# A change to a kernel

A Trainium2 kernel in raw Bass. Each change is traced through the code before it is run; then its result is given, and at the end why.

## The inputs

The reference program's inputs, by name, type and shape:

~~~text
x: float32 [8, 128, 256]
ctx_2048: float32 [8, 128, 256]
mask_BxS2_bk0: bool [8, 128]
g_xattn: float32 [2]
g_ffn: float32 [2]
L0_ffn_gate_w: float32 [256, 8]
L0_ffn_gate_b: float32 [8]
L0_ffn_w1: float32 [8, 256, 1024]
L0_ffn_b1: float32 [8, 1024]
L0_ffn_w2: float32 [8, 1024, 256]
L0_ffn_b2: float32 [8, 256]
L1_ffn_gate_w: float32 [64, 256]
L1_ffn_experts_w1: float32 [64, 176, 256]
L1_ffn_experts_w2: float32 [64, 256, 176]
L1_ffn_shared_gate_up: float32 [704, 256]
L1_ffn_shared_down: float32 [256, 352]
~~~

## The kernel

This version passes the check below. Parts that the changes do not touch are left out, as marked.

~~~python
import concourse.bass as bass
from concourse import mybir
from contextlib import ExitStack
F32 = mybir.dt.float32
F32R = mybir.dt.float32r
U8 = mybir.dt.uint8
ALU = mybir.AluOpType
ACT = mybir.ActivationFunctionType
AX_X = mybir.AxisListType.X
P = 128
B, S, D = 8, 128, 256
KD = D // P
TOK = B * S
HALF = TOK // 2
PAIRS = B // 2
E0, F0, TOP0 = 8, 1024, 2
E1, I1, TOP1, SH1 = 64, 176, 6, 352
EPS = 1e-5
NEG = -1e30
ROUNDS = 8
CH0 = F0 // P
EPR0 = E0 // ROUNDS
EPR1 = E1 // ROUNDS
# ... lines 24 to 29 stand in the diff
LAST = STEPS0 + STEPSH + STEPS1
WB_SH = CH0 * ROUNDS
WB1 = WB_SH + 2 * SHC
CREDIT = 2
def loads_before(layer, slot):
# ... lines 35 to 43 stand in the diff
        def sem(name):
            return stack.enter_context(nc.semaphore(name))
        xs = sb("xs", [P, B, D])
        xn = sb("xn", [P, B, D])
        xn_t = sb("xn_t", [P, KD, TOK])
        xt_hi = sb("xt_hi", [P, KD, TOK], F32R)
        xt_lo = sb("xt_lo", [P, KD, TOK], F32R)
        ctx_sb = sb("ctx_sb", [P, B, D])
        ctx_tsb = sb("ctx_tsb", [P, B, KD, S])
        mask_sb = sb("mask_sb", [P, B, S], U8)
# ... lines 54 to 60 left out
        row_inv = sb("row_inv", [P, B])
        row_gain = sb("row_gain", [P, B])
        stats = sb("stats", [P, B, 6])
        mean_var = sb("mean_var", [P, B, 2])
        std = sb("std", [P, B])
        rstd = sb("rstd", [P, B])
        gate_sb = [sb("gate0_sb", [P, KD, E0]), sb("gate1_sb", [P, KD, E1])]
        gate_b_sb = sb("gate_b_sb", [P, E0])
# ... lines 69 to 108 stand in the diff
        xn_turned, xn_t_ready, xt_hi_ready, xt_lo_ready = (sem(n) for n in ("xn_turned", "xn_t_ready", "xt_hi_ready", "xt_lo_ready"))
# ... lines 110 to 170 stand in the diff
            sp.wait_ge(stored, 16 * PAIRS)
        @block.gpsimd
        def _(pool):
            pool.memset(zero[:], 0.0).then_inc(const_ready, 1)
            pool.memset(ident[:], 0.0).then_inc(const_ready, 1)
            pool.wait_ge(const_ready, 2)
            pool.affine_select(out=ident[:], in_=ident[:], compare_op=ALU.not_equal, fill=1.0, base=0,
                               pattern=[[-1, P]], channel_multiplier=1).then_inc(const_ready, 1)
            pool.memset(scratch[:, 0:1], 0.0).then_inc(act_done, CREDIT)
            pool.memset(scratch[:, 1:2], 0.0).then_inc(mult_done, CREDIT)
            pool.memset(scratch[:, 2:3], 0.0).then_inc(down_done, CREDIT)
            pool.memset(scratch[:, 3:4], 0.0).then_inc(lo_done, CREDIT)
            def split(t, loads, block_no, free_after):
                pool.wait_ge(w_in[t], 16 * loads)
                if free_after is not None:
                    pool.wait_ge(down_done, free_after)
                pool.tensor_tensor(w_hi[:, t, :], stage[:, t, :], zero[:].broadcast_to([P, 2 * D]), ALU.add).then_inc(split_hi, 1)
                pool.wait_ge(split_hi, block_no + 1)
                pool.tensor_tensor(w_lo[:, t, :], stage[:, t, :], w_hi[:, t, :].bitcast(F32), ALU.subtract
# ... lines 190 to 203 stand in the diff
                    free = after_step(2 * ((ROUNDS - 1) * CH0 + t) + 1)
                else:
                    free = None
                split(t, loads_before(1, t) + 1, WB1 + t, free)
            with pool.Fori(1, ROUNDS) as i:
                for t in range(CH1):
                    split(t, i + (loads_before(1, t) + 1), i * CH1 + (WB1 + t),
                          (i - 1) * (2 * CH1) + after_step(BASE1 + 2 * t + 1))
        @block.tensor
        def _(pe):
            def turn_norm(n):
                for q in range(PAIRS):
                    for b in (2 * q, 2 * q + 1):
                        pe.wait_ge(xn_ready, (0, 1, 3)[n] * B + b + 1)
                        for k in range(KD):
                            m = nc.tensor.transpose(ps_t[q][:, k * 2 * S + (b % 2) * S:k * 2 * S + (b % 2 + 1) * S],
                                                    xn[:, b, k * P:(k + 1) * P], ident[:])
# ... lines 221 to 226 left out
            def up(dst, t, half, first_col):
                for k in range(KD):
                    m = three(dst, (w_hi, w_lo), lambda w: w[:, t, first_col + k * P:first_col + (k + 1) * P],
                              (xt_hi, xt_lo), lambda v: v[:, k, half * HALF:(half + 1) * HALF], k == 0, k == KD - 1)
                return m
            def down(t, half, start, stop):
                for d in range(KD):
                    m = three(ps_o[2 * d + half][:], (w_hi, w_lo), lambda w: w[:, t, D + d * P:D + (d + 1) * P],
                              (hid_hi, hid_lo), lambda v: v[:, half, :], start, stop)
                m.then_inc(down_done, 1)
            def up_step(half, t, step, block_no):
                if half == 0:
# ... lines 239 to 248 stand in the diff
                wbase = 0 if layer == 0 else WB1
                steps = 2 * chunks
                for s in range(steps):
                    ahead = s + 2
                    wrap = ahead >= steps
                    t, half = (ahead % steps) // 2, s % 2
                    if not (last and wrap):
# ... lines 256 to 290 stand in the diff
                pe.wait_ge(score1_ready, b + 1)
                for k in range(KD):
                    m = nc.tensor.matmul(ps_o[b // 2][:, (b % 2) * D:(b % 2 + 1) * D], ctx_tsb[:, b, k, :],
                                         score1[:, b % 2, k * D:(k + 1) * D], start=(k == 0), stop=(k == KD - 1))
                m.then_inc(read1_ready, 1)
            def turn_output(layer):
                pe.wait_ge(y_ready_act, 2 * (layer + 1))
                pe.wait_ge(y_ready_dve, 2 * (layer + 1))
                for b in range(B):
                    for d in range(KD):
                        m = nc.tensor.transpose(ps_t[b // 2][:, (b % 2) * D + d * P:(b % 2) * D + (d + 1) * P],
                                                y_t[:, d, b * S:(b + 1) * S], ident[:])
# ... lines 303 to 306 left out
            pe.wait_ge(ctx_t_in, 16)
            for b in range(B):
                pe.wait_ge(xn_t_ready, b // 2 + 1)
                for k in range(KD):
                    m = nc.tensor.matmul(ps_o[b // 4][:, (b % 4) * S:(b % 4 + 1) * S], xn_t[:, k, b * S:(b + 1) * S],
# ... lines 312 to 314 left out
            for b in range(B):
                pe.wait_ge(probs_ready, b + 1)
                m = nc.tensor.transpose(ps_o[2 + b // 4][:, (b % 4) * S:(b % 4 + 1) * S], probs[:, b, :], ident[:])
                if b % 4 == 3:
                    m.then_inc(probs_turned, 1)
            pe.wait_ge(ctx_in, 16)
            for b in range(B):
                pe.wait_ge(probs_t_ready, b // 4 + 1)
# ... lines 323 to 337 stand in the diff
                pe.wait_ge(xn_ready, 2 * B + b + 1)
                if b >= 4:
                    pe.wait_ge(score1_ready, b - 3)
                for k in range(KD):
                    m = nc.tensor.matmul(ps_t[b % 4][:, k * D:(k + 1) * D], xn[:, b, k * P:(k + 1) * P],
                                         ctx_sb[:, b, :], start=True, stop=True)
                m.then_inc(score1_done, 1)
                if b >= 1:
# ... lines 346 to 394 stand in the diff
                    nc.scalar.activation(y_t[:, 0, half * HALF:(half + 1) * HALF], ps_o[half][:], ACT.Copy,
                                         scale=tanh_g[:, 2 + layer:3 + layer]).then_inc(y_ready_act, 1)
            act.dma_start(mask_sb[:], mask.partition_broadcast(P)).then_inc(small_in, 16)
            act.dma_start(gains[:, 0:2], g_xattn.partition_broadcast(P)).then_inc(small_in, 16)
            act.dma_start(gains[:, 2:4], g_ffn.partition_broadcast(P)).then_inc(small_in, 16)
            root(0)
            act.wait_ge(small_in, 16 * 8)
            nc.scalar.activation(tanh_g[:], gains[:], ACT.Tanh).then_inc(gains_ready, 1)
            take_turned(0)
            for b in range(B):
                act.wait_ge(max_ready, b // 4 + 1)
                nc.scalar.activation(probs[:, b, :], masked[:, b, :], ACT.Exp, bias=neg_max[:, b:b + 1],
                                     scale=float(D) ** -0.5, accum_out=row_sum[:, b:b + 1]).then_inc(probs_ready, 1)
            for g in range(2):
                act.wait_ge(probs_turned, g + 1)
                nc.scalar.activation(probs_t[:, 4 * g:4 * g + 4, :].rearrange("p b s -> p (b s)"), ps_o[2 + g][:],
# ... lines 411 to 420 stand in the diff
                for s in range(2 * CH0):
                    step(s % 2, i * (2 * CH0) + s, ACT.Gelu_apprx_tanh, b1_round[:, s // 2:s // 2 + 1])
            outputs(0)
            root(2)
            for b in range(B):
                act.wait_ge(score1_done, b + 1)
                if b >= 2:
                    act.wait_ge(read1_ready, b - 1)
                nc.scalar.activation(score1[:, b % 2, :], ps_t[b % 4][:], ACT.Sigmoid, scale=float(S) ** -0.5
# ... lines 430 to 438 stand in the diff
            outputs(1)
        @block.vector
        def _(dve):
            count = [0]
            def link(ins):
                count[0] += 1
# ... lines 445 to 480 stand in the diff
                else:
# ... lines 482 to 524 stand in the diff
                    nc.vector.tensor_scalar(y_t[:, 1, half * HALF:(half + 1) * HALF], ps_o[2 + half][:],
                                            tanh_g[:, 2 + layer:3 + layer], None, ALU.mult).then_inc(y_ready_dve, 1)
                for q in range(PAIRS):
                    dve.wait_ge(y_turned, PAIRS * layer + q + 1)
                    pair = xs[:, 2 * q:2 * q + 2, :].rearrange("p b d -> p (b d)")
                    m = nc.vector.tensor_tensor(pair, ps_t[q][:], pair, ALU.add)
                    m.then_inc(out_ready, 1)
                dve.wait_ge(out_ready, PAIRS * (layer + 1))
            nc.vector.memset(masked, NEG)
            nc.vector.memset(pext[0][:], -1.0)
# ... lines 535 to 544 stand in the diff
                dve.wait_ge(score0_ready, g + 1)
                part = masked[:, 4 * g:4 * g + 4, :]
                link(nc.vector.copy_predicated(part, mask_sb[:, 4 * g:4 * g + 4, :],
                                               ps_o[g][:].rearrange("p (b s) -> p b s", b=4)))
                link(nc.vector.tensor_reduce(row_max[:, 4 * g:4 * g + 4], part, AX_X, ALU.max))
                nc.vector.tensor_scalar(neg_max[:, 4 * g:4 * g + 4], row_max[:, 4 * g:4 * g + 4], -float(D) ** -0.5, None,
                                        ALU.mult).then_inc(max_ready, 1)
            dve.wait_ge(probs_ready, B)
            link(nc.vector.reciprocal(row_inv[:], row_sum[:]))
            dve.wait_ge(gains_ready, 1)
            link(nc.vector.scalar_tensor_tensor(row_gain[:], row_inv[:], tanh_g[:, 0:1], valid_u8[:], ALU.mult, ALU.mult))
            for b in range(B):
                dve.wait_ge(read0_ready, 2 * (b // 2) + 2)
                m = nc.vector.scalar_tensor_tensor(xs[:, b, :], ps_t[b // 2][:, (b % 2) * D:(b % 2 + 1) * D],
# ... lines 559 to 570 stand in the diff
                dve.wait_ge(read1_ready, 2 * (b // 2) + 2)
                m = nc.vector.scalar_tensor_tensor(xs[:, b, :], ps_o[b // 2][:, (b % 2) * D:(b % 2 + 1) * D],
# ... lines 573 to 586 stand in the diff
    import concourse.bacc as bacc
    from concourse.bass_utils import run_bass_kernel_spmd
    a = {k: np.ascontiguousarray(v) for k, v in inputs.items()}
    def up_layout(rows):
        return rows.reshape(-1, P, KD, P).transpose(0, 3, 2, 1).reshape(-1, P, D)
    def padded(rows):
# ... lines 593 to 600 stand in the diff
        "ctx_t": a["ctx_2048"].reshape(B, S, KD, P).transpose(3, 0, 2, 1),
        "mask": a["mask_BxS2_bk0"],
        "g_xattn": a["g_xattn"],
        "g_ffn": a["g_ffn"],
        "gate0": a["L0_ffn_gate_w"].reshape(KD, P, E0).transpose(1, 0, 2),
        "gate0_b": a["L0_ffn_gate_b"],
        "w0": np.concatenate([up_layout(a["L0_ffn_w1"].transpose(0, 2, 1).reshape(E0 * F0, D)),
                              a["L0_ffn_w2"].reshape(-1, P, D)], axis=2),
        "b1": a["L0_ffn_b1"].reshape(-1, P).T,
        "b2": a["L0_ffn_b2"],
        "gate1": a["L1_ffn_gate_w"].reshape(E1, KD, P).transpose(2, 1, 0),
        "w1": np.concatenate([up_layout(a["L1_ffn_experts_w1"].reshape(E1 * I1, D)),
# ... lines 613 to 619 stand in the diff
    for name, v in arrays.items():
        arrays[name] = v = np.ascontiguousarray(v)
        args[name] = nc.dram_tensor(f"in_{name}", v.shape, mybir.dt.from_np(v.dtype), kind="ExternalInput").ap()
    out = nc.dram_tensor("out_x", (B, S, D), F32, kind="ExternalOutput").ap()
    flamingo_kernel(nc, **args, out=out)
    r = run_bass_kernel_spmd(nc, [{f"in_{k}": v for k, v in arrays.items()}], core_ids=[0])
    return r.results[0]["out_x"]
~~~

## The check

Each version is built for the chip and then run in the instruction-level simulator with its race detector on. The run must end, and the outputs must be finite and agree with the reference within bounds. A version can fail by a data race, a semaphore race, a deadlock, NaN or inf, wrong values, a read of memory that it has not written, or a refusal by the build. The simulator fills memory that was never written with NaN and refuses most reads of bytes that still belong to an earlier tile.

## Change 1, to the kernel above

~~~diff
--- before.py
+++ after.py
@@ -24,6 +24,9 @@
 CH1 = EPR1 * I1 // P
 SHC = -(-SH1 // P)
 SLOTS = CH1
+CSLOTS = 4
+SPAN0 = CH0 // 2
+COMB_AT = 3
 STEPS0, STEPSH, STEPS1 = 2 * CH0 * ROUNDS, 2 * SHC, 2 * CH1 * ROUNDS
 BASE_SH = STEPS0
 BASE1 = STEPS0 + STEPSH
@@ -35,9 +38,19 @@
     if layer == 0:
         return 0
     return (ROUNDS if slot < CH0 else 0) + (1 if slot < 2 * SHC else 0)
+def pieces(t):
+    found, row = [], t * P
+    while row < (t + 1) * P:
+        expert = row // I1
+        end = min((expert + 1) * I1, (t + 1) * P)
+        found.append((expert, row - t * P, end - t * P))
+        row = end
+    return found
+def spread_loads(slot, chunks):
+    return sum(len(pieces(t)) for t in range(chunks) if t % CSLOTS == slot)
 def flamingo_kernel(nc, x, ctx, ctx_t, mask, g_xattn, g_ffn, gate0, gate0_b, w0, b1, b2,
-                    gate1, w1, w_shared, sel_rows, out):
-    comb_rows = nc.dram_tensor("comb_rows", (2, 2, E1, TOK), F32).ap()
+                    gate1, w1, w_shared, out):
+    comb_rows = nc.dram_tensor("comb_rows", (2, E1, TOK), F32).ap()
     with ExitStack() as stack:
         def sb(name, shape, dt=F32):
             return stack.enter_context(nc.sbuf_tensor(name, shape, dt))
@@ -69,40 +82,34 @@
         b1_sb = sb("b1_sb", [P, WB_SH])
         b1_round = sb("b1_round", [P, CH0])
         b2_sb = sb("b2_sb", [E0, D])
-        sel_f = sb("sel_f", [2 * EPR1, CH1, P])
-        sel = sb("sel", [2 * EPR1, CH1, P], F32R)
-        ones_f = sb("ones_f", [2, P])
-        ones2 = sb("ones2", [2, P], F32R)
         stage = sb("stage", [P, SLOTS, 2 * D])
         w_hi = sb("w_hi", [P, SLOTS, 2 * D], F32R)
         w_lo = sb("w_lo", [P, SLOTS, 2 * D], F32R)
-        act_out = sb("act_out", [P, 2, HALF])
-        hid = sb("hid", [P, 2, HALF])
         hid_hi = sb("hid_hi", [P, 2, HALF], F32R)
         hid_lo = sb("hid_lo", [P, 2, HALF], F32R)
         y_t = sb("y_t", [P, KD, TOK])
         masked = y_t[:, 0, :].rearrange("p (b s) -> p b s", b=B)
         probs = y_t[:, 1, :].rearrange("p (b s) -> p b s", b=B)
-        probs_t = hid[:].rearrange("p h (b s) -> p (h b) s", s=S)
-        score1 = act_out
+        shared_act = y_t[:, 0, :].rearrange("p (h t) -> p h t", h=2)
+        shared_hid = y_t[:, 1, :].rearrange("p (h t) -> p h t", h=2)
+        probs_t = sb("probs_t", [P, B, S])
+        score1 = sb("score1", [P, 2, 2 * D])
         logit = sb("logit", [P, B * E1])
         expo = sb("expo", [P, B * E1])
         pext = [sb("pext0", [P, B, E0 + 8 - TOP0]), sb("pext1", [P, B, E1 + 8 - TOP1])]
         prep = [sb("prep0", [P, B, E0 + 8 - TOP0]), sb("prep1", [P, B, E1 + 8 - TOP1])]
         top8 = sb("top8", [P, B, 8])
         comb = sb("comb", [P, B, E1])
-        comb_t = sb("comb_t", [E0, TOK])
-        comb_hi = sb("comb_hi", [E1, TOK], F32R)
-        comb_lo = sb("comb_lo", [E1, TOK], F32R)
-        comb_next = sb("comb_next", [2 * EPR1, TOK])
-        comb_cur = sb("comb_cur", [2 * EPR1, TOK], F32R)
+        comb_t = sb("comb_t", [E1, TOK])
+        comb_b = sb("comb_b", [P, CSLOTS, TOK])
         zero = sb("zero", [P, 1])
         scratch = sb("scratch", [P, 4])
         ps_h = [stack.enter_context(nc.psum_tensor(f"ps_h{i}", [P, HALF], F32)) for i in range(2)]
-        ps_c = [stack.enter_context(nc.psum_tensor(f"ps_c{i}", [P, HALF], F32)) for i in range(2)]
+        ps_a = [stack.enter_context(nc.psum_tensor(f"ps_a{i}", [P, HALF], F32)) for i in range(2)]
         ps_o = [stack.enter_context(nc.psum_tensor(f"ps_o{i}", [P, HALF], F32)) for i in range(4)]
-        ps_t = ps_h + ps_c
-        x_in, ctx_in, ctx_t_in, small_in, sel_in = (sem(n) for n in ("x_in", "ctx_in", "ctx_t_in", "small_in", "sel_in"))
+        ps_t = ps_h + ps_a
+        x_in = [sem(f"x_in{q}") for q in range(PAIRS)]
+        ctx_in, ctx_t_in, small_in = (sem(n) for n in ("ctx_in", "ctx_t_in", "small_in"))
         const_ready = sem("const_ready")
         vec = sem("vec")
         gains_ready, var_ready, std_ready, xn_ready = (sem(n) for n in ("gains_ready", "var_ready", "std_ready", "xn_ready"))
@@ -110,61 +117,82 @@
         score0_ready, max_ready, probs_ready, probs_turned, probs_t_ready, read0_ready = (
             sem(n) for n in ("score0_ready", "max_ready", "probs_ready", "probs_turned", "probs_t_ready", "read0_ready"))
         score1_done, score1_ready, read1_ready, read1_used = (sem(n) for n in ("score1_done", "score1_ready", "read1_ready", "read1_used"))
-        logits_done, shifted_ready, expo_ready, comb_ready, comb_turned, comb_t_ready, comb_split, comb_out = (
-            sem(n) for n in ("logits_done", "shifted_ready", "expo_ready", "comb_ready", "comb_turned", "comb_t_ready", "comb_split", "comb_out"))
+        logits_done, shifted_ready, expo_ready, comb_ready, comb_turned, comb_t_ready, comb_out = (
+            sem(n) for n in ("logits_done", "shifted_ready", "expo_ready", "comb_ready", "comb_turned", "comb_t_ready", "comb_out"))
         w_in = [sem(f"w_in{t}") for t in range(SLOTS)]
-        w_split, comb_in, comb_copied = sem("w_split"), sem("comb_in"), sem("comb_copied")
-        up_done, sel_done, act_done, mult_done, hi_done, lo_done, down_done = (
-            sem(n) for n in ("up_done", "sel_done", "act_done", "mult_done", "hi_done", "lo_done", "down_done"))
+        w_split = sem("w_split")
+        comb_in = [sem(f"comb_in{c}") for c in range(CSLOTS)]
+        up_done, linear_done, act_done, mult_done, hi_done, lo_done, down_done = (
+            sem(n) for n in ("up_done", "linear_done", "act_done", "mult_done", "hi_done", "lo_done", "down_done"))
         y_ready_act, y_ready_dve, y_turned, out_ready, stored = (
             sem(n) for n in ("y_ready_act", "y_ready_dve", "y_turned", "out_ready", "stored"))
         split_hi, bias_ready = sem("split_hi"), sem("bias_ready")
         block = stack.enter_context(nc.Block())
         @block.sync
         def _(sp):
-            for q in range(4):
-                sp.dma_start(xs[:, 2 * q:2 * q + 2, :], x[2 * q:2 * q + 2].rearrange("b s d -> s b d")).then_inc(x_in, 16)
+            for q in range(PAIRS):
+                sp.dma_start(xs[:, 2 * q:2 * q + 2, :], x[2 * q:2 * q + 2].rearrange("b s d -> s b d")).then_inc(x_in[q], 16)
             sp.dma_start(ctx_tsb[:], ctx_t).then_inc(ctx_t_in, 16)
             sp.dma_start(ctx_sb[:], ctx.rearrange("b s d -> s b d")).then_inc(ctx_in, 16)
             for dst, src in ((gate_sb[0][:], gate0), (gate_sb[1][:], gate1), (gate_b_sb[:], gate0_b.partition_broadcast(P)),
                              (b1_sb[:], b1), (b2_sb[:], b2)):
                 sp.dma_start(dst, src).then_inc(small_in, 16)
-            sp.dma_start(sel_f[:], sel_rows).then_inc(sel_in, 16)
-            def load_weights(source, layer, i, t, block_no):
-                if block_no is not None:
-                    sp.wait_ge(w_split, block_no + 1)
-                sp.dma_start(stage[:, t, :], source[i, t]).then_inc(w_in[t], 16)
-            def load_comb(layer, n, source_round, epr):
-                if n is not None:
-                    sp.wait_ge(comb_copied, n)
-                for half in range(2):
-                    sp.dma_start(comb_next[half * epr:(half + 1) * epr, :],
-                                 comb_rows[layer, half].rearrange("(r e) t -> r e t", e=epr)[source_round]
-                                 ).then_inc(comb_in, 16)
+            def load_weights(block, t, split_no):
+                if split_no is not None:
+                    sp.wait_ge(w_split, split_no)
+                sp.dma_start(stage[:, t, :], block).then_inc(w_in[t], 16)
+            def spread0(i, part, steps_done):
+                if steps_done is not None:
+                    sp.wait_ge(mult_done, steps_done)
+                sp.dma_start(comb_b[:, part, :], comb_rows[0, i].partition_broadcast(P)).then_inc(comb_in[part], 16)
+            def spread1(i, t, steps_done):
+                if steps_done is not None:
+                    sp.wait_ge(mult_done, steps_done)
+                for expert, first, end in pieces(t):
+                    sp.dma_start(comb_b[first:end, t % CSLOTS, :],
+                                 comb_rows1[i, expert].partition_broadcast(end - first)).then_inc(comb_in[t % CSLOTS], 16)
+            def round0(i, first, last):
+                for t in range(CH0):
+                    if t % SPAN0 == 0:
+                        spread0(i, t // SPAN0, None if first else
+                                (i - 1) * (2 * CH0) + (2 * (t + SPAN0) + CREDIT))
+                    if not last:
+                        load_weights(w0_v[i + 1, t], t, i * CH0 + (t + 1))
+                    elif t < 2 * SHC:
+                        load_weights(w_shared[t], t, i * CH0 + (t + 1))
+                    else:
+                        load_weights(w1_v[0, t], t, i * CH0 + (t + 1))
+            def round1(i, first, last):
+                for t in range(CH1):
+                    if t >= CSLOTS:
+                        free = i * (2 * CH1) + (BASE1 + 2 * (t - CSLOTS + 1) + CREDIT)
+                    elif first:
+                        free = STEPS0 + CREDIT
+                    else:
+                        before = max(u for u in range(CH1) if u % CSLOTS == t)
+                        free = (i - 1) * (2 * CH1) + (BASE1 + 2 * (before + 1) + CREDIT)
+                    spread1(i, t, free)
+                    if not last:
+                        load_weights(w1_v[i + 1, t], t, i * CH1 + (WB1 + t + 1))
             w0_v = w0.rearrange("(i t) p n -> i t p n", t=CH0)
             w1_v = w1.rearrange("(i t) p n -> i t p n", t=CH1)
+            comb_rows1 = comb_rows[1].rearrange("(i e) t -> i e t", e=EPR1)
             for t in range(CH0):
-                load_weights(w0_v, 0, 0, t, None)
+                load_weights(w0_v[0, t], t, None)
+            for t in range(CH0, CH1):
+                load_weights(w1_v[0, t], t, None)
+            sp.wait_ge(comb_out, 16)
+            round0(0, True, False)
+            with sp.Fori(1, ROUNDS - 1) as i:
+                round0(i, False, False)
+            round0(ROUNDS - 1, False, True)
+            for t in range(2 * SHC):
+                load_weights(w1_v[0, t], t, WB_SH + t + 1)
             sp.wait_ge(comb_out, 32)
-            load_comb(0, None, 0, EPR0)
-            with sp.Fori(1, ROUNDS) as i:
-                for t in range(CH0):
-                    load_weights(w0_v, 0, i, t, (i - 1) * CH0 + t)
-                    if t == 0:
-                        load_comb(0, i, i, EPR0)
-            for j in range(2 * SHC):
-                sp.wait_ge(w_split, (ROUNDS - 1) * CH0 + j + 1)
-                sp.dma_start(stage[:, j, :], w_shared[j]).then_inc(w_in[j], 16)
-            for t in list(range(2 * SHC, CH1)) + list(range(2 * SHC)):
-                before = WB_SH + t if t < 2 * SHC else ((ROUNDS - 1) * CH0 + t if t < CH0 else None)
-                load_weights(w1_v, 1, 0, t, before)
-            sp.wait_ge(comb_out, 64)
-            load_comb(1, ROUNDS, 0, EPR1)
-            with sp.Fori(1, ROUNDS) as i:
-                for t in range(CH1):
-                    load_weights(w1_v, 1, i, t, (i - 1) * CH1 + t + WB1)
-                    if t == 0:
-                        load_comb(1, i + ROUNDS, i, EPR1)
+            round1(0, True, False)
+            with sp.Fori(1, ROUNDS - 1) as i:
+                round1(i, False, False)
+            round1(ROUNDS - 1, False, True)
             for q in range(PAIRS):
                 sp.wait_ge(out_ready, PAIRS + q + 1)
                 sp.dma_start(out[2 * q:2 * q + 2].rearrange("b s d -> s b d"), xs[:, 2 * q:2 * q + 2, :]).then_inc(stored, 16)
@@ -190,14 +218,22 @@
                                    ).then_inc(w_split, 1)
             def after_step(step):
                 return step + 1 + CREDIT
+            def lower_half(n):
+                for q in range(PAIRS):
+                    pool.wait_ge(xt_hi_ready, PAIRS * n + q + 1)
+                    cols = slice(q * 2 * S, (q + 1) * 2 * S)
+                    pool.tensor_tensor(xt_lo[:, :, cols], xn_t[:, :, cols], xt_hi[:, :, cols].bitcast(F32),
+                                       ALU.subtract).then_inc(xt_lo_ready, 1)
             for t in range(CH0):
                 split(t, 1, t, None)
+            lower_half(0)
             with pool.Fori(1, ROUNDS) as i:
                 for t in range(CH0):
                     split(t, i + 1, i * CH0 + t, (i - 1) * (2 * CH0) + after_step(2 * t + 1))
             for j in range(2 * SHC):
                 split(j, ROUNDS + 1, WB_SH + j, after_step(2 * ((ROUNDS - 1) * CH0 + j) + 1))
-            for n, t in enumerate(range(CH1)):
+            lower_half(1)
+            for t in range(CH1):
                 if t < 2 * SHC:
                     free = after_step(BASE_SH + 2 * (t % SHC) + 1)
                 elif t < CH0:
@@ -239,10 +275,6 @@
                     pe.wait_ge(w_split, block_no + 1)
                 pe.wait_ge(act_done, step + 1)
                 up(ps_h[half][:], t, half, 0).then_inc(up_done, 1)
-            def select(half, lhs, rounds_copied, rows):
-                pe.wait_ge(comb_copied, rounds_copied)
-                nc.tensor.matmul(ps_c[half][:], lhs, comb_cur[0:rows, half * HALF:(half + 1) * HALF],
-                                 start=True, stop=True).then_inc(sel_done, 1)
             def round_steps(layer, i, last):
                 chunks = CH0 if layer == 0 else CH1
                 base = 0 if layer == 0 else BASE1
@@ -256,35 +288,24 @@
                         up_step(half, t, i * steps + (base + ahead), i * chunks + (wbase + ahead // 2))
                     pe.wait_ge(lo_done, i * steps + (base + s + 1 + CREDIT))
                     down(s // 2, half, False, last and s >= steps - 2)
-                    if last and wrap:
-                        continue
-                    if layer == 1:
-                        select(half, sel[:, t, :], i + (ROUNDS + 1 + (1 if wrap else 0)), 2 * EPR1)
-                    elif t == 0:
-                        select(half, ones2[:], i + 2, 2 * EPR0)
             def rounds(layer):
-                base, wbase = (0, 0) if layer == 0 else (BASE1, WB1)
-                for half in range(2):
-                    up_step(half, 0, base + half, wbase)
-                    if layer == 0:
-                        select(half, ones2[:], 1, 2 * EPR0)
-                    else:
-                        select(half, sel[:, 0, :], ROUNDS + 1, 2 * EPR1)
                 with pe.Fori(0, ROUNDS - 1) as i:
                     round_steps(layer, i, False)
                 round_steps(layer, ROUNDS - 1, True)
-            def router(layer):
+            def logits(layer, bank):
                 experts = (E0, E1)[layer]
                 for b in range(B):
                     pe.wait_ge(xn_t_ready, PAIRS * (layer + 1) + b // 2 + 1)
                     for k in range(KD):
-                        m = nc.tensor.matmul(ps_o[0][:, b * experts:(b + 1) * experts],
+                        m = nc.tensor.matmul(bank[:, b * experts:(b + 1) * experts],
                                              xn_t[:, k, b * S:(b + 1) * S], gate_sb[layer][:, k, :],
                                              start=(k == 0), stop=(k == KD - 1))
                 m.then_inc(logits_done, 1)
+            def turn_comb(layer, banks):
+                experts = (E0, E1)[layer]
                 pe.wait_ge(comb_ready, layer + 1)
                 for b in range(B):
-                    m = nc.tensor.transpose(ps_o[1 + b // 4][0:experts, (b % 4) * S:(b % 4 + 1) * S],
+                    m = nc.tensor.transpose(banks[b // 4][0:experts, (b % 4) * S:(b % 4 + 1) * S],
                                             comb[:, b, 0:experts], ident[:])
                 m.then_inc(comb_turned, 1)
             def read1(b):
@@ -323,15 +344,16 @@
                 nc.tensor.matmul(ps_t[b // 2][:, (b % 2) * D:(b % 2 + 1) * D], probs_t[:, b, :], ctx_sb[:, b, :],
                                  start=True, stop=True).then_inc(read0_ready, 1)
             turn_norm(1)
-            router(0)
+            logits(0, ps_o[0])
+            for half in range(2):
+                pe.wait_ge(xt_lo_ready, 2 * half + 2)
+                up_step(half, 0, half, 0)
+            turn_comb(0, ps_o[1:3])
             pe.wait_ge(comb_t_ready, 2)
-            pe.wait_ge(comb_split, 1)
             for d in range(KD):
                 for half in range(2):
                     nc.tensor.matmul(ps_o[2 * d + half][:], b2_sb[:, d * P:(d + 1) * P],
-                                     comb_t[:, half * HALF:(half + 1) * HALF], start=True, stop=False)
-            pe.wait_ge(xt_hi_ready, PAIRS)
-            pe.wait_ge(xt_lo_ready, PAIRS)
+                                     comb_t[0:E0, half * HALF:(half + 1) * HALF], start=True, stop=False)
             rounds(0)
             turn_output(0)
             for b in range(B):
@@ -346,49 +368,73 @@
                     read1(b - 1)
             read1(B - 1)
             turn_norm(2)
-            router(1)
-            pe.wait_ge(comb_split, 2)
-            pe.wait_ge(xt_hi_ready, 2 * PAIRS)
-            pe.wait_ge(xt_lo_ready, 2 * PAIRS)
-            for s in range(STEPSH + 2):
-                if s < STEPSH:
-                    up_step(s % 2, s // 2, BASE_SH + s, WB_SH + SHC + s // 2)
-                if s >= 2:
-                    pe.wait_ge(lo_done, BASE_SH + s - 1 + CREDIT)
-                    down((s - 2) // 2, s % 2, s < 4, False)
-                if s < STEPSH:
-                    up(ps_c[s % 2][:], SHC + s // 2, s % 2, 0).then_inc(sel_done, 1)
+            logits(1, ps_a[0])
+            for s in range(STEPSH):
+                if s < 2:
+                    pe.wait_ge(xt_lo_ready, PAIRS + 2 * s + 2)
+                if s % 2 == 0:
+                    pe.wait_ge(w_split, WB_SH + s // 2 + 1)
+                pe.wait_ge(act_done, BASE_SH + s + CREDIT)
+                up(ps_h[0][:], s // 2, s % 2, 0).then_inc(up_done, 1)
+                if s % 2 == 0:
+                    pe.wait_ge(w_split, WB_SH + SHC + s // 2 + 1)
+                pe.wait_ge(mult_done, BASE_SH + s + CREDIT)
+                up(ps_h[1][:], SHC + s // 2, s % 2, 0).then_inc(linear_done, 1)
+                if s >= 1:
+                    pe.wait_ge(lo_done, BASE_SH + s + CREDIT)
+                    down((s - 1) // 2, (s - 1) % 2, s < 3, False)
+                if s == COMB_AT:
+                    turn_comb(1, ps_a)
+            pe.wait_ge(act_done, BASE1 + CREDIT)
+            up_step(0, 0, BASE1, WB1)
+            pe.wait_ge(mult_done, BASE1 + CREDIT)
+            up_step(1, 0, BASE1 + 1, WB1)
+            pe.wait_ge(lo_done, BASE1 + CREDIT)
+            down(SHC - 1, 1, False, False)
             rounds(1)
             turn_output(1)
         @block.scalar
         def _(act):
             def root(n):
-                act.wait_ge(var_ready, n + 1)
-                nc.scalar.activation(std[:], mean_var[:, :, 1], ACT.Sqrt).then_inc(std_ready, 1)
+                for g in range(2):
+                    act.wait_ge(var_ready, 2 * n + g + 1)
+                    nc.scalar.activation(std[:, 4 * g:4 * g + 4], mean_var[:, 4 * g:4 * g + 4, 1], ACT.Sqrt
+                                         ).then_inc(std_ready, 1)
             def take_turned(n):
                 for q in range(PAIRS):
                     act.wait_ge(xn_turned, PAIRS * n + q + 1)
                     nc.scalar.activation(xn_t[:, :, q * 2 * S:(q + 1) * 2 * S],
                                          ps_t[q][:].rearrange("p (k t) -> p k t", k=KD), ACT.Copy).then_inc(xn_t_ready, 1)
-                    if n > 0:
-                        act.wait_ge(xn_t_ready, PAIRS * n + q + 1)
-                        nc.scalar.activation(xt_hi[:, :, q * 2 * S:(q + 1) * 2 * S],
-                                             xn_t[:, :, q * 2 * S:(q + 1) * 2 * S], ACT.Copy).then_inc(xt_hi_ready, 1)
-            def router(layer):
+                for q in range(PAIRS if n > 0 else 0):
+                    act.wait_ge(xn_t_ready, PAIRS * n + q + 1)
+                    nc.scalar.activation(xt_hi[:, :, q * 2 * S:(q + 1) * 2 * S],
+                                         xn_t[:, :, q * 2 * S:(q + 1) * 2 * S], ACT.Copy).then_inc(xt_hi_ready, 1)
+            def exponent(layer):
                 act.wait_ge(shifted_ready, layer + 1)
                 n = B * (E0, E1)[layer]
                 nc.scalar.activation(expo[:, 0:n], logit[:, 0:n], ACT.Exp).then_inc(expo_ready, 1)
-                act.wait_ge(comb_split, layer + 1)
-                for half, rows in enumerate((comb_hi, comb_lo)):
-                    act.dma_start(comb_rows[layer, half, 0:(E0, E1)[layer], :], rows[0:(E0, E1)[layer], :].bitcast(F32)
-                                  ).then_inc(comb_out, 16)
+            def take_comb(layer, banks):
+                experts = (E0, E1)[layer]
+                act.wait_ge(comb_turned, layer + 1)
+                for g in range(2):
+                    nc.scalar.activation(comb_t[0:experts, g * HALF:(g + 1) * HALF], banks[g][0:experts, :], ACT.Copy
+                                         ).then_inc(comb_t_ready, 1)
+                act.wait_ge(comb_t_ready, 2 * (layer + 1))
+                act.dma_start(comb_rows[layer, 0:experts, :], comb_t[0:experts, :]).then_inc(comb_out, 16)
+            def upper_half(half, step_no, hidden):
+                act.wait_ge(mult_done, step_no + 1 + CREDIT)
+                act.wait_ge(down_done, step_no + 1)
+                nc.scalar.activation(hid_hi[:, half, :], hidden, ACT.Copy).then_inc(hi_done, 1)
             def step(half, step_no, func, bias):
                 act.wait_ge(up_done, step_no + 1)
-                act.wait_ge(mult_done, step_no + 1)
-                nc.scalar.activation(act_out[:, half, :], ps_h[half][:], func, bias=bias).then_inc(act_done, 1)
-                act.wait_ge(mult_done, step_no + 1 + CREDIT)
-                act.wait_ge(down_done, step_no + 1)
-                nc.scalar.activation(hid_hi[:, half, :], hid[:, half, :], ACT.Copy).then_inc(hi_done, 1)
+                act.wait_ge(lo_done, step_no + 1)
+                nc.scalar.activation(ps_a[half][:], ps_h[half][:], func, bias=bias).then_inc(act_done, 1)
+                upper_half(half, step_no, ps_a[half][:])
+            def shared_step(half, step_no):
+                act.wait_ge(up_done, step_no + 1)
+                act.wait_ge(lo_done, step_no + 1)
+                nc.scalar.activation(shared_act[:, half, :], ps_h[0][:], ACT.Silu).then_inc(act_done, 1)
+                upper_half(half, step_no, shared_hid[:, half, :])
             def outputs(layer):
                 for half in range(2):
                     act.wait_ge(down_done, (STEPS0, LAST)[layer] + CREDIT)
@@ -411,10 +457,9 @@
                                      ACT.Copy).then_inc(probs_t_ready, 1)
             root(1)
             take_turned(1)
-            router(0)
-            for g in range(2):
-                nc.scalar.activation(comb_t[:, g * HALF:(g + 1) * HALF], ps_o[1 + g][0:E0, :], ACT.Copy
-                                     ).then_inc(comb_t_ready, 1)
+            exponent(0)
+            take_comb(0, ps_o[1:3])
+            nc.scalar.preload_act_table(ACT.Gelu_apprx_tanh)
             with act.Fori(0, ROUNDS) as i:
                 nc.scalar.activation(b1_round[:], b1_sb[:, bass.ds(i * CH0, CH0)], ACT.Copy).then_inc(bias_ready, 1)
                 act.wait_ge(bias_ready, i + 1)
@@ -430,9 +475,11 @@
                                      ).then_inc(score1_ready, 1)
             root(3)
             take_turned(2)
-            router(1)
+            exponent(1)
             for s in range(STEPSH):
-                step(s % 2, BASE_SH + s, ACT.Silu, 0.0)
+                shared_step(s % 2, BASE_SH + s)
+                if s == COMB_AT:
+                    take_comb(1, ps_a)
             with act.Fori(0, ROUNDS) as i:
                 for s in range(2 * CH1):
                     step(s % 2, i * (2 * CH1) + (BASE1 + s), ACT.Silu, 0.0)
@@ -445,36 +492,33 @@
                 ins.then_inc(vec, 1)
                 dve.wait_ge(vec, count[0])
             def layernorm(n):
-                for b in range(B):
-                    if n == 0 and b % 2 == 0:
-                        dve.wait_ge(x_in, 16 * PAIRS)
-                    m = nc.vector.bn_stats(stats[:, b, :], xs[:, b, :])
-                link(m)
-                for b in range(B):
-                    m = nc.vector.bn_aggr(mean_var[:, b, :], stats[:, b, :])
-                link(m)
-                nc.vector.tensor_scalar(mean_var[:, :, 1], mean_var[:, :, 1], EPS, None, ALU.add).then_inc(var_ready, 1)
-                dve.wait_ge(std_ready, n + 1)
-                link(nc.vector.reciprocal(rstd[:], std[:]))
-                for b in range(B):
-                    nc.vector.tensor_scalar(xn[:, b, :], xs[:, b, :], mean_var[:, b, 0:1], rstd[:, b:b + 1],
-                                            ALU.subtract, ALU.mult).then_inc(xn_ready, 1)
+                for g in range(2):
+                    part = slice(4 * g, 4 * g + 4)
+                    for b in range(4 * g, 4 * g + 4):
+                        if n == 0 and b % 2 == 0:
+                            dve.wait_ge(x_in[b // 2], 16)
+                        m = nc.vector.bn_stats(stats[:, b, :], xs[:, b, :])
+                    link(m)
+                    for b in range(4 * g, 4 * g + 4):
+                        m = nc.vector.bn_aggr(mean_var[:, b, :], stats[:, b, :])
+                    link(m)
+                    nc.vector.tensor_scalar(mean_var[:, part, 1], mean_var[:, part, 1], EPS, None, ALU.add
+                                            ).then_inc(var_ready, 1)
+                for g in range(2):
+                    part = slice(4 * g, 4 * g + 4)
+                    dve.wait_ge(std_ready, 2 * n + g + 1)
+                    link(nc.vector.reciprocal(rstd[:, part], std[:, part]))
+                    for b in range(4 * g, 4 * g + 4):
+                        nc.vector.tensor_scalar(xn[:, b, :], xs[:, b, :], mean_var[:, b, 0:1], rstd[:, b:b + 1],
+                                                ALU.subtract, ALU.mult).then_inc(xn_ready, 1)
                 dve.wait_ge(xn_ready, B * (n + 1))
-            def lower_half(n):
-                for q in range(PAIRS):
-                    dve.wait_ge(xt_hi_ready, PAIRS * n + q + 1)
-                    cols = slice(q * 2 * S, (q + 1) * 2 * S)
-                    nc.vector.tensor_tensor(xt_lo[:, :, cols], xn_t[:, :, cols], xt_hi[:, :, cols].bitcast(F32),
-                                            ALU.subtract).then_inc(xt_lo_ready, 1)
-                dve.wait_ge(xt_lo_ready, PAIRS * (n + 1))
             def over(v, n):
                 return v.unsqueeze(2).broadcast_to([P, B, n])
-            def router(layer):
-                experts, top = ((E0, TOP0), (E1, TOP1))[layer]
-                lg = logit[:, 0:B * experts].rearrange("p (b e) -> p b e", b=B)
-                ex = expo[:, 0:B * experts].rearrange("p (b e) -> p b e", b=B)
-                raw = ps_o[0][:, 0:B * experts].rearrange("p (b e) -> p b e", b=B)
-                pe_, pr = pext[layer], prep[layer]
+            def routed(v, layer):
+                return v[:, 0:B * (E0, E1)[layer]].rearrange("p (b e) -> p b e", b=B)
+            def shift(layer, bank):
+                experts = (E0, E1)[layer]
+                lg, raw = routed(logit, layer), routed(bank, layer)
                 dve.wait_ge(logits_done, layer + 1)
                 if layer == 0:
                     link(nc.vector.tensor_tensor(lg, raw, gate_b_sb[:].unsqueeze(1).broadcast_to([P, B, E0]), ALU.add))
@@ -482,43 +526,45 @@
                     link(nc.vector.tensor_copy(lg, raw))
                 link(nc.vector.tensor_reduce(row_max[:], lg, AX_X, ALU.max))
                 nc.vector.tensor_tensor(lg, lg, over(row_max[:], experts), ALU.subtract).then_inc(shifted_ready, 1)
+            def find_top(layer):
+                experts, top = ((E0, TOP0), (E1, TOP1))[layer]
+                ex, with_marks, without_top = routed(expo, layer), pext[layer], prep[layer]
                 dve.wait_ge(expo_ready, layer + 1)
                 link(nc.vector.tensor_reduce(row_sum[:], ex, AX_X, ALU.add))
                 link(nc.vector.reciprocal(row_inv[:], row_sum[:]))
-                link(nc.vector.tensor_tensor(pe_[:, :, 0:experts], ex, over(row_inv[:], experts), ALU.mult))
+                link(nc.vector.tensor_tensor(with_marks[:, :, 0:experts], ex, over(row_inv[:], experts), ALU.mult))
                 for b in range(B):
-                    m = nc.vector.max(top8[:, b, :], pe_[:, b, 0:experts])
+                    m = nc.vector.max(top8[:, b, :], with_marks[:, b, 0:experts])
                 link(m)
                 link(nc.vector.memset(top8[:, :, top:8], -1.0))
                 for b in range(B):
-                    m = nc.vector.match_replace(pr[:, b, :], top8[:, b, :], pe_[:, b, :], 0.0)
+                    m = nc.vector.match_replace(without_top[:, b, :], top8[:, b, :], with_marks[:, b, :], 0.0)
                 link(m)
+            def combine(layer):
+                experts, top = ((E0, TOP0), (E1, TOP1))[layer]
+                ex = routed(expo, layer)
                 link(nc.vector.tensor_reduce(row_sum[:], top8[:, :, 0:top], AX_X, ALU.add))
                 link(nc.vector.reciprocal(row_inv[:], row_sum[:]))
-                link(nc.vector.tensor_tensor(ex, pe_[:, :, 0:experts], pr[:, :, 0:experts], ALU.subtract))
+                link(nc.vector.tensor_tensor(ex, pext[layer][:, :, 0:experts], prep[layer][:, :, 0:experts], ALU.subtract))
                 nc.vector.tensor_tensor(comb[:, :, 0:experts], ex, over(row_inv[:], experts), ALU.mult
                                         ).then_inc(comb_ready, 1)
-                dve.wait_ge(comb_turned, layer + 1)
-                for g in range(2):
-                    cols = slice(g * HALF, (g + 1) * HALF)
-                    bank = ps_o[1 + g][0:experts, :]
-                    link(nc.vector.tensor_copy(comb_hi[0:experts, cols], bank))
-                    m = nc.vector.tensor_tensor(comb_lo[0:experts, cols], bank, comb_hi[0:experts, cols].bitcast(F32),
-                                                ALU.subtract)
-                m.then_inc(comb_split, 1)
-                dve.wait_ge(comb_split, layer + 1)
-            def copy_comb(n, rows):
-                dve.wait_ge(comb_in, n)
-                nc.vector.tensor_copy(comb_cur[0:rows, :], comb_next[0:rows, :]).then_inc(comb_copied, 1)
-            def step(half, step_no, sel_no):
+            def lower(half, step_no, hidden):
+                dve.wait_ge(hi_done, step_no + 1)
+                nc.vector.tensor_tensor(hid_lo[:, half, :], hidden, hid_hi[:, half, :].bitcast(F32),
+                                        ALU.subtract).then_inc(lo_done, 1)
+            def step(half, step_no, slot, loads):
                 dve.wait_ge(act_done, step_no + 1 + CREDIT)
-                if sel_no is not None:
-                    dve.wait_ge(sel_done, sel_no)
-                dve.wait_ge(lo_done, step_no + 1)
-                nc.vector.tensor_tensor(hid[:, half, :], ps_c[half][:], act_out[:, half, :], ALU.mult).then_inc(mult_done, 1)
-                dve.wait_ge(hi_done, step_no + 1)
-                nc.vector.tensor_tensor(hid_lo[:, half, :], hid[:, half, :], hid_hi[:, half, :].bitcast(F32),
-                                        ALU.subtract).then_inc(lo_done, 1)
+                if loads is not None:
+                    dve.wait_ge(comb_in[slot], loads)
+                nc.vector.tensor_tensor(ps_a[half][:], ps_a[half][:], comb_b[:, slot, half * HALF:(half + 1) * HALF],
+                                        ALU.mult).then_inc(mult_done, 1)
+                lower(half, step_no, ps_a[half][:])
+            def shared_step(half, step_no, linear_no):
+                dve.wait_ge(act_done, step_no + 1 + CREDIT)
+                dve.wait_ge(linear_done, linear_no + 1)
+                nc.vector.tensor_tensor(shared_hid[:, half, :], ps_h[1][:], shared_act[:, half, :], ALU.mult
+                                        ).then_inc(mult_done, 1)
+                lower(half, step_no, shared_hid[:, half, :])
             def outputs(layer):
                 for half in range(2):
                     dve.wait_ge(down_done, (STEPS0, LAST)[layer] + CREDIT)
@@ -535,10 +581,6 @@
             nc.vector.memset(pext[1][:], -1.0)
             link(nc.vector.memset(stats[:], 0.0))
             layernorm(0)
-            link(nc.vector.memset(ones_f[:], 1.0))
-            nc.vector.tensor_copy(ones2[:], ones_f[:])
-            dve.wait_ge(sel_in, 16)
-            link(nc.vector.tensor_copy(sel[:], sel_f[:]))
             dve.wait_ge(small_in, 16 * 8)
             link(nc.vector.tensor_reduce(valid_u8[:], mask_sb[:], AX_X, ALU.max))
             for g in range(2):
@@ -559,12 +601,13 @@
                                                    row_gain[:, b:b + 1], xs[:, b, :], ALU.mult, ALU.add)
             link(m)
             layernorm(1)
-            lower_half(0)
-            router(0)
+            shift(0, ps_o[0])
+            find_top(0)
+            combine(0)
             with dve.Fori(0, ROUNDS) as i:
-                copy_comb(i * 32 + 32, 2 * EPR0)
                 for s in range(2 * CH0):
-                    step(s % 2, i * (2 * CH0) + s, i * 2 + (s + 1) if s < 2 else None)
+                    chunk = s // 2
+                    step(s % 2, i * (2 * CH0) + s, chunk // SPAN0, i * 16 + 16 if s % (2 * SPAN0) == 0 else None)
             outputs(0)
             layernorm(2)
             for b in range(B):
@@ -573,14 +616,19 @@
                                                    tanh_g[:, 1:2], xs[:, b, :], ALU.mult, ALU.add)
             link(m)
             layernorm(3)
-            lower_half(1)
-            router(1)
-            for s in range(STEPSH):
-                step(s % 2, BASE_SH + s, 2 * ROUNDS + s + 1)
+            shift(1, ps_a[0])
+            find_top(1)
+            shared_step(0, BASE_SH, 0)
+            combine(1)
+            for s in range(1, STEPSH):
+                shared_step(s % 2, BASE_SH + s, s)
             with dve.Fori(0, ROUNDS) as i:
-                copy_comb(i * 32 + (ROUNDS + 1) * 32, 2 * EPR1)
                 for s in range(2 * CH1):
-                    step(s % 2, i * (2 * CH1) + (BASE1 + s), i * (2 * CH1) + (2 * ROUNDS + STEPSH + s + 1))
+                    chunk, slot = s // 2, s // 2 % CSLOTS
+                    layer0 = ROUNDS if slot < CH0 // SPAN0 else 0
+                    loads = (i * (16 * spread_loads(slot, CH1)) + 16 * (layer0 + spread_loads(slot, chunk + 1))
+                             if s % 2 == 0 else None)
+                    step(s % 2, i * (2 * CH1) + (BASE1 + s), slot, loads)
             outputs(1)
 def kernel(**inputs):
     import numpy as np
@@ -593,8 +641,6 @@
         return np.concatenate([rows, np.zeros((SHC * P - rows.shape[0], rows.shape[1]), rows.dtype)])
     gu = a["L1_ffn_shared_gate_up"]
     down = padded(a["L1_ffn_shared_down"].T).reshape(SHC, P, D)
-    sel_rows = np.zeros((2, EPR1, CH1 * P), np.float32)
-    sel_rows[:, np.arange(CH1 * P) // I1, np.arange(CH1 * P)] = 1.0
     arrays = {
         "x": a["x"],
         "ctx": a["ctx_2048"],
@@ -613,7 +659,6 @@
                               a["L1_ffn_experts_w2"].transpose(0, 2, 1).reshape(-1, P, D)], axis=2),
         "w_shared": np.concatenate([np.concatenate([up_layout(padded(gu[:SH1])), down], axis=2),
                                     np.concatenate([up_layout(padded(gu[SH1:])), np.zeros_like(down)], axis=2)]),
-        "sel_rows": sel_rows.reshape(2 * EPR1, CH1, P),
     }
     nc = bacc.Bacc("TRN2", target_bir_lowering=False, num_devices=1)
     args = {}
~~~

### Trace

1. Inventory, in diff order.
   - Constants: adds CSLOTS=4, SPAN0=4, COMB_AT=3.
   - Helpers: adds `pieces` and `spread_loads`; `comb_rows` becomes (2,E1,TOK) and `sel_rows` goes.
   - SBUF: `sel*`, `ones*`, `act_out`, `hid`, `comb_hi/lo/next/cur` go. `comb_b` [P,4,TOK], `probs_t` and `score1` come, and `shared_act`/`shared_hid` alias `y_t`.
   - PSUM: `ps_c` becomes `ps_a`, with `ps_t = ps_h + ps_a`.
   - Semaphores: `x_in` and `comb_in` become lists, `linear_done` is new, and `sel_in`, `sel_done`, `comb_split` and `comb_copied` go.
   - SP: new load order in `round0` and `round1`.
   - Pool: takes over `lower_half`.
   - PE: `logits`/`turn_comb` split with chosen banks, first up steps moved earlier, shared loop rewritten.
   - ACT: `root` in two groups, `take_turned` in two loops, `take_comb`, and steps through `ps_a`.
   - DVE: grouped `layernorm`, split router, in-place multiply in `ps_a`.

2. SBUF. Removed per partition: `act_out` and `hid` 8 KiB, `sel_f` and `sel` 11 KiB, `ones` 1 KiB, comb buffers 16 KiB. Added: `comb_b` 16 KiB, `probs_t` 4 KiB, `score1` 4 KiB. The total shrinks. PSUM stays at 2+2+4 = 8 banks.

3. Weight loads. CH0=8, CH1=11, SHC=3, so WB_SH=64 and WB1=70. Round i=0 loads block 1 slot t after `w_split` reaches t+1. Round i=7 waits 57+t and loads `w_shared` for t<6, w1 for t=6,7. Slots 8 to 10 get w1 at the start, slots 0 to 5 after `WB_SH + t + 1`. Pool expects `loads_before(1,t)+1`: 10 for t<6, 9 for t=6,7, 1 for 8 to 10. The counts agree.

4. Layer 0 `comb_b`. For i=1, t=0, `spread0` waits `mult_done` 0+2*4+2 = 10, that is eight multiplies, all that used part 0. At t=4 it waits 18. DVE waits `i * 16 + 16` at s=0 and s=8. Only one load per part is in flight, so no other increment can meet the wait.

5. Layer 1 `comb_b`. Chunks 0, 4 and 8 use slot 0. The load for t=4 waits BASE1+2*1+2, the two multiplies of chunk 0. For i≥1, t=0, `before`=8 and the wait covers multiplies through chunk 8. The `layer0` term gives 8 for slots 0 and 1. This closes.

6. Can the `ps_a` step collide between engines? ACT writes after `lo_done >= step_no+1`, so step s-2 is finished with that half. DVE multiplies after `act_done >= s+3`. ACT reads the product after `mult_done >= s+3`. DVE subtracts after `hi_done >= s+1`. Each pair is linked. Each DVE instruction has one PSUM input and one SBUF input, within the Trainium skill's PSUM limit of one PSUM tensor input per VectorE instruction.

7. Early up steps in layer 0. Half 0 waits `xt_lo_ready` 2. Pool produced that after `xt_hi_ready` 2, and the copy for q=1 waited `xn_t_ready` 6, so `ps_t[0]` and `ps_t[1]` have been read. The write into `ps_h[0]` and later `ps_h[1]` is safe. `logits(0, ps_o[0])` touches no `ps_t` bank.

8. `logits(1, ps_a[0])`. `ps_t = ps_h + ps_a` makes `ps_a[0]` the same bank as `ps_t[2]`. Just before, `turn_norm(2)` puts xn for batches 4 and 5 into `ps_t[2]`. ACT's `take_turned(2)` reads it at q=2, after `xn_turned` 11, and then raises `xn_t_ready` to 11. Does PE wait for that 11 before writing?
   - The wait is `PAIRS * (layer + 1) + b // 2 + 1`. With layer 1, b=0 this is 8+0+1 = 9.
   - Previous `take_turned` calls left 8, so 9 means only the q=0 copy is done.
   - PE then issues a matmul into `bank[:, 0:64]`, columns of `ps_t[2]` that ACT still has to read at q=2. b=1 waits 9 too, and b=2 and b=3 wait 10. Only b=4 and b=5 wait 11.
   - The matmuls for b=0 to 3 therefore write columns 0 to 255 of the bank with no edge from ACT's read.

9. Could another edge supply the order? PE's later waits in `turn_norm(2)` are on `xn_ready`, raised by DVE. DVE's waits there are on `std_ready`, from ACT's `root(3)`, which precedes `take_turned(2)`. PE's own order puts its transposes before the matmuls, but says nothing about ACT's read. Program order on ACT does not help either: the increment to 9 belongs to an earlier copy. Lines 221 to 226 are left out, but the printed transpose loop shows no `xn_t_ready` wait and the verdict does not rest on them. The old text used `ps_o[0]` here, which is disjoint from `ps_t`, so its per-pair wait was enough.

10. What the overlap does: the Trainium skill's PSUM page says that a TensorE write and a ScalarE read on the same bank and quadrant at once collide, and that PSUM has to be guarded by semaphore per bank. If PE gets ahead, ACT also copies logits as xn for batches 4 and 5.

11. Remaining shared loop. At s=0 the waits are `xt_lo_ready` 6, `w_split` 65 and 68, and `act_done` BASE_SH+2, which covers all layer 0 step activations. Down runs one step behind: s=1 and s=2 start the accumulators, later ones add, and the last (chunk 2, half 1) follows the loop. The w1 split of slot 0 needs the down of shared step 1, issued at s=2. No cycle appears.

12. `turn_comb(1, ps_a)` at s=3. DVE runs `combine(1)` after shared step 0, and PE's lower-half wait at s=2 needs DVE's step 1, which follows `combine`. DVE had read `ps_a[0]` in `shift`. ACT takes the result after shared step 3, before any layer 1 step writes `ps_a`. This is ordered.

13. `layernorm` groups: ACT reads `mean_var` columns of batches 0 to 3 while DVE writes 4 to 7, which are disjoint. `std_ready` 2n+g+1 matches two increments per call.

14. Weighing. Loads, credits and the step chain balance, and no operand looks illegal. One fault stands: the layer 1 logits go into bank `ps_a[0]`, which is `ps_t[2]`, guarded at b=0 by `xn_t_ready` 9 where 11 is needed. The order is missing on every schedule, whether or not the timing makes the accesses touch. The race detector is forecast to report PE's write against ACT's read there, before wrong values can be compared.

Verdict before the run: it fails with a data race (chance of passing: 6 in 100).

### Result

The version failed with a data race.

~~~text
PsumBankConflict: PSUM bank conflict (core 0): Activation READ(ps_a0) and the earlier PE WRITE(ps_a0) both use PSUM bank 2, partitions 0-31, and nothing orders them: the earlier instruction is PE instruction #1700 and engine Activation is only synchronized with PE instructions through #1688.
Prior Instruction I-1628 :  PE Matmult out=[dt.float32@ps_a0_set+192:[[512, 128], [1, 64]]] in=[dt.float32@gate1_sb_set+64:[[128, 128], [1, 64]], dt.float32@xn_t_set+1408:[[2048, 128], [1, 128]]] start_tensor_calc=False stop_tensor_calc=True tile_size=(128, 128) tile_position=(0, 0) 
Current Instruction I-2776 : ACT Activation wait:S[xn_turned]>=11 out=[dt.float32@xn_t_set+512:[[2048, 128], [1024, 2], [1, 256]]] in=[dt.float32@ps_a0_set:[[512, 128], [1, 512]], 0, 1, 0] func=ActivationFunctionType.Copy  update:S[xn_t_ready]++1
~~~

## Trying a fix

Step 8 found this: PE #1700, at column 192 with `xn_t` offset 1408, is batch 3's second matmul. ACT's `xn_turned` 11 copy knows PE only through #1688. A repair that keeps the chosen bank must put that copy before the first logits; a wait for `xn_t_ready` 11 does so.

~~~diff
--- before.py
+++ after.py
@@ -369,4 +369,5 @@
             read1(B - 1)
             turn_norm(2)
+            pe.wait_ge(xn_t_ready, 2 * PAIRS + 3)
             logits(1, ps_a[0])
             for s in range(STEPSH):
~~~

The count 11 comes from ACT's copy of `ps_t[2]`, so every logits write follows that read. No cycle arises: `turn_norm(2)` has already issued all its transposes, and ACT's first three copies need nothing later from PE. Space is unchanged. The printed shared steps, combine-weight transposes and layer 1 loads appear ordered; the remaining risk is a fault or numerical mismatch after this first stop. Chance of passing: 87 in 100.

The patched version passed the check.

The pass confirms that ACT's pair 2 copy was the only missing order that the check found; the patched version was not run on a chip. The patch cures the fault without excess order: 11 is exactly the count that this copy raises. The first logits now also follow the copy of pair 1, which stands before that of pair 2 on ACT. The try's claim of no cycle rests in part on the left-out lines of `turn_norm`, where `xn_turned` is raised; the message, which ties the wait for 11 to PE #1688, ahead of the logits, and the pass bear it out. Returning the logits to `ps_o[0]` would be another place to mend, untried.

## Why change 1 failed

The deciding rule is that two engines using one PSUM bank in the same 32-partition quadrant need an ordering edge, whichever name reaches it. Before the change the layer 1 router wrote `ps_o[0]`, which is not in `ps_t`, so a wait per pair for its operand was enough. A chip can be harmed too (not run): by the Trainium skill's PSUM page, simultaneous accesses to one bank and quadrant raise an error and can return wrong data.

The trace in hindsight. Step 11's list of the waits at s=0 leaves out `mult_done` BASE_SH+2, which does not change its conclusion. Step 8 decided the case, and its counts hold. Step 9 closed the remaining door by showing that PE's `xn_ready` waits lead back only to `root(3)`, ahead of `take_turned(2)`. Its claim that the verdict does not rest on the left-out lines 221 to 226 is too strong: they hold the rest of `turn_norm`, where a wait for `xn_t_ready` 11 would have given the order. The message shows that no such order exists. The patched version bears out the orders that the other steps found, in the simulator only, and the run showed no second fault behind the first.

To carry over. When a matmul output moves to a bank that an alias list such as `ps_t` also names, recount its existing waits against the other engines' accesses to that bank in the same quadrants: a wait that covers the operand per pair need not cover the bank.
